# A change to a kernel

A Trainium2 kernel in raw Bass. Each change is traced through the code before it is run; then its result is given, and at the end why.

## The inputs

From the reference program:

~~~python
kernel_name = 'mk_adj_preln_d1_adj_r2_9de3f3'
_drawn_inputs = setup_inputs
def setup_inputs(seed: int=0):
    np.random.seed(seed)
    _w = jnp.asarray
    def _rec_inputs():
        import jax
        import jax.numpy as jnp
        _gk = jax.random.key(seed)
        x = -0.003407 + 1.001 * jax.random.normal(jax.random.fold_in(_gk, 1), (3327, 128), jnp.float32)
        _w = (1.0 + jnp.arange(3327, dtype=jnp.float32)) ** (-0.5)
        _w = _w / _w.mean()
        _pij = jnp.clip(0.00120228 * _w[:, None] * _w[None, :], 0.0, 1.0)
        _a = jax.random.uniform(jax.random.fold_in(_gk, 2), (3327, 3327)) < _pij
        _a = jnp.logical_or(_a, jnp.swapaxes(_a, -1, -2))
        _a = jnp.logical_or(_a, jnp.eye(3327, dtype=bool))
        _af = _a.astype(jnp.float32)
        _af = _af * jax.random.uniform(jax.random.fold_in(_gk, 3), (3327, 3327), jnp.float32, 0.05, 1)
        adj = _af
        return (x, adj)
    x, adj = _rec_inputs()
    def _L0_gnn_setup():
        import jax, jax.numpy as jnp
        import numpy as np
        N = 512
        IN_DIM = 128
        OUT_DIM = 128
        HEADS = 4
        def _gatv2_head(x, A_shape, w1, w2, a, Wlin):
            x1 = x @ w1
            x2 = x @ w2
            E = jax.nn.leaky_relu(x1[:, None, :] + x2[None, :, :], negative_slope=0.01)
            s = E @ a
            s = jnp.tanh(s / 8.0) * 8.0
            s = jnp.exp(s) * A_shape
            s = s / jnp.sum(s, axis=-1, keepdims=True)
            out = s @ x @ Wlin.T
            return jax.nn.leaky_relu(out, negative_slope=0.01)
        key = jax.random.key(seed)
        ks = jax.random.split(key, 7)
        x = jax.random.normal(ks[0], (N, IN_DIM), dtype=jnp.float32)
        A_shape = jax.random.uniform(ks[1], (N, N), dtype=jnp.float32)
        w1 = jax.random.normal(ks[2], (HEADS, IN_DIM, OUT_DIM), dtype=jnp.float32)
        w2 = jax.random.normal(ks[3], (HEADS, IN_DIM, OUT_DIM), dtype=jnp.float32)
        a = jax.random.normal(ks[4], (HEADS, OUT_DIM), dtype=jnp.float32)
        Wlin = jax.random.normal(ks[5], (HEADS, OUT_DIM, IN_DIM), dtype=jnp.float32) * (1.0 / np.sqrt(IN_DIM))
        w = jax.random.normal(ks[6], (OUT_DIM * HEADS, OUT_DIM), dtype=jnp.float32)
        return {'x': x, 'A_shape': A_shape, 'w1': w1, 'w2': w2, 'a': a, 'Wlin': Wlin, 'w': w}
    _L0_gnn_all = _L0_gnn_setup()
    _L0_gnn_in = {k: v for k, v in _L0_gnn_all.items() if k in ('w1', 'w2', 'a', 'Wlin', 'w')}
    del _L0_gnn_all
    return {'x': x, 'adj': adj, 'L0_gnn_w1': _L0_gnn_in['w1'], 'L0_gnn_w2': _L0_gnn_in['w2'], 'L0_gnn_a': _L0_gnn_in['a'], 'L0_gnn_Wlin': _L0_gnn_in['Wlin'], 'L0_gnn_w': _L0_gnn_in['w']}
def setup_inputs(seed=0):
    import zlib
    import numpy as np
    out = dict(_drawn_inputs(seed))
    spreads = {}
    factors = {}
    for name, (base, spread) in spreads.items():
        noise = np.random.default_rng([zlib.crc32(name.encode()), seed]).standard_normal(out[name].shape)
        drawn = base * np.exp(spread * noise) if base else spread * noise
        out[name] = jnp.asarray(drawn.astype(out[name].dtype))
    for name, factor in factors.items():
        out[name] = (out[name] * factor).astype(out[name].dtype)
    return out
~~~

## The kernel

This version passes the check below. Parts that the changes do not touch are left out, as marked.

~~~python
import concourse.bass as bass
from concourse import mybir
from contextlib import ExitStack
P = 128
def gatv2_kernel(nc, x, adj, w1, w2, a, wlin, w, out):
    f32, bf16 = mybir.dt.float32, mybir.dt.bfloat16
    u32, i32 = mybir.dt.uint32, mybir.dt.int32
    ALU, ACT, AX = mybir.AluOpType, mybir.ActivationFunctionType, mybir.AxisListType
    N, D = x.shape
    H = w1.shape[0]
    HD = H * D
    NB = (N + P - 1) // P
    LAST = N - P
    SEG = 8
    SW = (N + SEG - 1) // SEG
    NP = SEG * SW
    TOP = 8
    CAND = SEG * TOP
    RANKS = CAND // TOP
    PAIR = 2 * TOP
    REC = 20
    R_COL, R_KEYF, R_KEYU, R_BLK = 8, 16, 17, 18
    FIRST = 1
    CAP = FIRST + NB * P * RANKS * (SW // TOP)
    FILLERS = 5
    FAR = float(1 << 22)
    XW = HD + H
    TW = HD + H + D
    SLOPE = 0.01
    EPS = 1e-5
    ROUND = float(1 << 23)
    LO = 4
    assert NB % 2 == 0 and NB <= 32 and SW % TOP == 0 and CAP + FILLERS * P < FAR
    x1_dram = nc.dram_tensor("x1_table", (NB * P, XW), f32).ap()
    x2h_dram = nc.dram_tensor("x2h_table", (N, TW), f32).ap()
    list_dram = nc.dram_tensor("unit_list", (CAP + FILLERS * P, REC), f32).ap()
    ctx = ExitStack()
    with ctx:
        def sb(name, shape, dt):
            return ctx.enter_context(nc.sbuf_tensor(name, shape, dt))
        def pb(name, shape):
            return ctx.enter_context(nc.psum_tensor(name, shape, f32))
        def sem(name):
            return ctx.enter_context(nc.semaphore(name))
        ident = sb("ident", [P, P], f32)
        before = sb("before", [P, P], bf16)
        ones = sb("ones", [P, P], bf16)
        zeros = sb("zeros", [P, HD], bf16)
# ... lines 49 to 66 left out
        wlinT = sb("wlinT", [P, H, P], f32)
        w_sb = sb("w_sb", [P, H, P], f32)
        x_all = sb("x_all", [P, NB, D], f32)
# ... lines 70 to 74 left out
        adj_t = [sb(f"adj_t{v}", [P, NP], f32) for v in range(2)]
# ... lines 76 to 78 left out
        C_NEG, C_ROW, C_SEG = SEG, SEG + 1, SEG + 2
# ... lines 80 to 84 left out
        B_LO, M_LO, B_HI, M_HI, PER = range(5)
# ... lines 86 to 88 left out
        c_val = sb("c_val", [P, SEG, TOP], f32)
        c_idx = sb("c_idx", [P, SEG, TOP], u32)
        c_col = sb("c_col", [P, CAND], f32)
        key = sb("key", [P, CAND], f32)
# ... lines 93 to 98 left out
        top = sb("top", [P, 2, TOP], f32)
        match = sb("match", [P, PAIR, CAND], f32)
        far_top = sb("far_top", [P, 2, TOP], f32)
        rec_out = sb("rec_out", [P, 2, REC], f32)
# ... lines 103 to 112 left out
        rec = [sb(f"rec{u}", [P, REC], f32) for u in range(2)]
        adj_w = [sb(f"adj_w{u}", [P, TOP], f32) for u in range(2)]
        row_key = [sb(f"row_key{u}", [P, REC - R_KEYF], f32) for u in range(2)]
        ends = [sb(f"ends{u}", [1, 4], i32) for u in range(2)]
        x1_g = [sb(f"x1_g{u}", [P, XW], f32) for u in range(2)]
        g = [sb(f"g{u}", [P, TOP, TW], f32) for u in range(2)]
        h_g = [sb(f"h_g{u}", [P, TOP, D], f32) for u in range(2)]
# ... lines 120 to 127 left out
        onehot = [sb(f"onehot{z}", [P, P], f32) for z in range(2)]
        acc = sb("acc", [P, NB, HD + H], f32)
        x_norm = diag[:, 0:NB, :]
        x_sq = acc[:, :, 0:D]
        sign_dump = g[0][:].rearrange("p s c -> p (s c)")[:, 0:NP]
        den_inv = sb("den_inv", [P, 2, H], f32)
        y_t = sb("y_t", [P, 2, D], f32)
        mean_h = g[0][:].rearrange("p s c -> p (s c)")[:, 0:2 * HD].rearrange("p (v c) -> p v c", v=2)
        mean_hT = g[0][:].rearrange("p s c -> p (s c)")[:, 2 * HD:4 * HD]
        relu_T = g[1][:].rearrange("p s c -> p (s c)")[:, 0:2 * HD]
        leaky_T = g[1][:].rearrange("p s c -> p (s c)")[:, 2 * HD:4 * HD]
        banks = [pb(f"bank{i}", [P, 1024]) for i in range(4)]
        ps_t = banks[0][:, 0:512]
        ps_x1 = banks[0][:, 512:1024]
        ps_x2 = banks[1][:, 0:512]
        ps_xa = banks[1][:, 512:1024]
        ps_pos = banks[2][:, 0:512]
        ps_unit = banks[2][:, 512:1024]
        ps_row = [banks[3], banks[0]]
        s_x = sem("x_in")
        s_w = sem("weights_in")
        s_const = sem("constants_set")
        s_token = {e: sem(f"token_{e}") for e in ("sp", "act", "pe", "dve", "pool")}
# ... lines 151 to 174 left out
        s_rec_out = sem("records_out")
# ... lines 176 to 179 left out
        s_rec = [sem(f"records_in{u}") for u in range(2)]
        s_adj_w = [sem(f"adj_weights_in{u}") for u in range(2)]
        s_keys = [sem(f"row_keys_in{u}") for u in range(2)]
# ... lines 183 to 185 left out
        s_max_hi = sem("max_of_last_slots")
# ... lines 187 to 191 left out
        s_diag = sem("diagonals_ready")
# ... lines 193 to 198 left out
        s_mean = sem("means_ready")
        s_meanT_ps = sem("meansT_in_psum")
        s_meanT = sem("meansT_copied")
        s_lin_ps = sem("wlin_product_in_psum")
        s_relu = sem("relu_out_ready")
        s_lin = sem("leaky_out_ready")
        s_y_ps = sem("w_product_in_psum")
        s_y = sem("y_ready")
        s_out = sem("y_out")
        s_y_free = sem("y_left")
        RANGE_STEPS = 9
        SETUP_CONST = 14
        SETUP_W = 5 * 16
        def wait_turn(eng, who, s, value):
            eng.wait_ge(s, value)
            eng.sem_inc(s_token[who])
        def first_row(b):
            is_last = (b + (32 - (NB - 1))) >> 5
            row = b * P - is_last * (NB * P - N)
            return row.with_bounds(min_val=0, max_val=LAST)
        def next_block(k):
            return (k + 1).with_bounds(min_val=1, max_val=NB - 1)
        def tile_pairs(eng):
            n_units = eng.value_load(n_list[0:1, 0:1], min_val=0, max_val=CAP)
            n_tiles = (n_units + (P - 1)) >> 7
            return eng.snap((n_tiles + 3) >> 1)
        block = ctx.enter_context(nc.Block())
        @block.sync
        def _(sp):
            sp.dma_start(x_all[:, 0:NB - 1, :], x[0:(NB - 1) * P, :].rearrange("(b p) d -> p b d", p=P)).then_inc(s_x, 16)
            sp.dma_start(x_all[:, NB - 1, :], x[LAST:N, :]).then_inc(s_x, 16)
            sp.dma_start(w1_sb[:].rearrange("p (h o) -> p h o", h=H), w1.rearrange("h i o -> i h o")).then_inc(s_w, 16)
            sp.dma_start(w2_sb[:].rearrange("p (h o) -> p h o", h=H), w2.rearrange("h i o -> i h o")).then_inc(s_w, 16)
            sp.dma_start(a_sb[:], a.rearrange("(z h) o -> z (h o)", z=1).to_broadcast((P, HD))).then_inc(s_w, 16)
            sp.dma_start(wlin_sb[:], wlin.rearrange("h o i -> o h i")).then_inc(s_w, 16)
            sp.dma_start(w_sb[:], w.rearrange("(h o) n -> o h n", h=H)).then_inc(s_w, 16)
            with sp.Fori(0, NB // 2) as i:
                for v in range(2):
                    wait_turn(sp, "sp", s_adj_free, i * 2 + v + 1)
                    sp.dma_start(adj_t[v][:, 0:N], adj[bass.ds(first_row(i * 2 + v), P), :]).then_inc(s_adj[v], 16)
            sp.wait_ge(s_list, 1)
            n_pairs = tile_pairs(sp)
            for u in range(2):
                if u == 1:
                    sp.sem_inc(s_adj_w[u], 16)
                sp.sem_inc(s_keys[u], 32)
            sp.dma_start(rec[0][:], list_dram[FIRST:FIRST + P, :]).then_inc(s_rec[0], 16)
            with sp.Fori(0, n_pairs) as i:
                for u in range(2):
                    t = i * 2 + u
                    wait_turn(sp, "sp", s_max_hi, t + 1)
                    sp.dma_start(rec[1 - u][:], list_dram[bass.ds((t + 1) * P + FIRST, P), :]).then_inc(s_rec[1 - u], 16)
                    wait_turn(sp, "sp", s_prob, t + 1)
                    sp.dma_start(adj_w[u][:], list_dram[bass.ds(t * P + FIRST, P), 0:TOP]).then_inc(s_adj_w[u], 16)
                    wait_turn(sp, "sp", s_tile, t + 1)
                    sp.dma_start(row_key[u][:], list_dram[bass.ds(t * P + FIRST, P), R_KEYF:REC]).then_inc(s_keys[u], 16)
                    sp.dma_start(ends[u][:].bitcast(f32).rearrange("o (e z) -> o e z", z=2),
                                 list_dram[bass.ds(t * P + FIRST - 1, 2, P), R_BLK:REC]
                                 .rearrange("(o e) z -> o e z", o=1)).then_inc(s_keys[u], 16)
            for u in range(2):
                wait_turn(sp, "sp", s_rec[u], n_pairs * 16 + 16 * (1 - u))
                wait_turn(sp, "sp", s_adj_w[u], n_pairs * 16 + 16 * u)
                wait_turn(sp, "sp", s_keys[u], n_pairs * 32 + 32)
            with sp.Fori(0, NB // 2) as i:
                wait_turn(sp, "sp", s_y, i + 1)
                for v in range(2):
                    sp.dma_start(out[bass.ds(first_row(i * 2 + v), P), :], y_t[:, v, :]).then_inc(s_out, 16)
                    wait_turn(sp, "sp", s_out, (i * 2 + v + 1) * 16)
                sp.sem_inc(s_y_free, 1)
            sp.wait_ge(s_out, NB * 16)
        @block.gpsimd
        def _(pool):
            def const(ins):
                ins.then_inc(s_const, 1)
            def iota(t, pattern, base=0, mult=0):
                return pool.iota(t, pattern, base=base, channel_multiplier=mult, allow_small_or_imprecise_dtypes=True)
            const(pool.memset(ident[:], 0.0))
# ... lines 276 to 322 left out
                pool.memset(ends[u][:], 0)
                pool.memset(unit_den[u][:], 0.0)
            for z in range(2):
                pool.dma_start(list_dram[0:1, z * (REC // 2):(z + 1) * (REC // 2)],
                               zeros[0:1, 0:REC].bitcast(f32)).then_inc(s_rec_out, 16)
            with pool.Fori(0, NB // 2) as i:
                for v in range(2):
                    b = i * 2 + v
                    wait_turn(pool, "pool", s_row_cnt, b + 1)
                    pool.partition_all_reduce(most[v][:], count_max[v][:], P,
                                              bass.bass_isa.ReduceOp.max).then_inc(s_range, 1)
                    wait_turn(pool, "pool", s_range, b * RANGE_STEPS + 1)
                    pool.tensor_tensor(n_steps[0][:], most[v][0:1, :], per_step[:], ALU.mult).then_inc(s_range, 1)
# ... lines 336 to 380 left out
            def gather(u, slots, s):
                for k in slots:
                    pool.indirect_dma_start(g[u][:, k, :], None, x2h_dram, bass.IndirectOffsetOnAxis(
                        ap=rec[u][:, R_COL + k:R_COL + k + 1].bitcast(u32), axis=0), bounds_check=N - 1,
                        oob_is_err=False).then_inc(s, 16)
            def gather_lo(u):
                pool.indirect_dma_start(x1_g[u][:], None, x1_dram, bass.IndirectOffsetOnAxis(
                    ap=rec[u][:, R_KEYU:R_KEYU + 1].bitcast(u32), axis=0), bounds_check=NB * P - 1,
                    oob_is_err=False).then_inc(s_g_lo[u], 16)
                gather(u, range(LO), s_g_lo[u])
# ... lines 391 to 405 left out
        def _(act):
# ... lines 407 to 415 left out
            with act.Fori(0, NB // 2) as i:
                for v in range(2):
# ... lines 418 to 441 left out
                    wait_turn(act, "act", s_tab_out[1 - v], i * 32 + 32)
                    act.dma_start(x1_dram[bass.ds(b * P, P), :], x1_t[v][:]).then_inc(s_tab_out[v], 16)
                    act.dma_start(x2h_dram[bass.ds(first_row(b), P), :], x2h_t[v][:]).then_inc(s_tab_out[v], 16)
            act.wait_ge(s_list, 1)
            n_pairs = tile_pairs(act)
            with act.Fori(0, n_pairs) as i:
                for u in range(2):
                    t = i * 2 + u
                    wait_turn(act, "act", s_unit_ps, t + 1)
                    nc.scalar.activation(unit_sum[:], ps_unit, ACT.Copy).then_inc(s_unit, 1)
                    wait_turn(act, "act", s_g_lo[u], (i + 1) * (16 * (LO + 1)))
                    wait_turn(act, "act", s_g_hi[u], (i + 1) * (16 * (TOP - LO)))
                    nc.scalar.activation(h_g[u][:], g[u][:, :, XW:TW], ACT.Copy).then_inc(s_h_g, 1)
                    wait_turn(act, "act", s_prob, t + 2)
                    for k in range(TOP):
                        for h in range(H):
                            last = nc.scalar.activation(diag[:, k * H + h, :], ident[:], ACT.Copy,
                                                        scale=prob[:, k, h:h + 1])
                        last.then_inc(s_diag, 1)
                    wait_turn(act, "act", s_score, t + 2)
                    nc.scalar.activation(e_tanh[:], score[:].rearrange("p s h -> p (s h)"), ACT.Tanh, scale=0.125)
                    act.drain()
                    nc.scalar.activation(e_exp[:], e_tanh[:], ACT.Exp, scale=8.0).then_inc(s_exp, 1)
            def copy_means(i):
                for v in range(2):
                    wait_turn(act, "act", s_meanT_ps, i * 2 + v + 1)
                    nc.scalar.activation(
                        mean_hT.rearrange("p (h v r) -> p h v r", h=H, v=2)[:, :, v, :],
                        (ps_t if v == 0 else ps_x1).rearrange("p (h r) -> p h r", h=H), ACT.Copy).then_inc(s_meanT, 1)
            def relu(i):
                wait_turn(act, "act", s_lin_ps, i + 1)
                nc.scalar.activation(relu_T, banks[1][:], ACT.Relu, scale=1.0 - SLOPE).then_inc(s_relu, 1)
            copy_means(0)
            with act.Fori(0, NB // 2 - 1) as i:
                relu(i)
                copy_means(i + 1)
            relu(NB // 2 - 1)
        @block.tensor
        def _(pe):
            pe.wait_ge(s_const, SETUP_CONST)
            pe.wait_ge(s_w, SETUP_W)
            for h in range(H):
                last = nc.tensor.transpose(ps_x1[:, h * P:(h + 1) * P], wlin_sb[:, h, :], ident[:])
            last.then_inc(s_wlinT_ps, 1)
            nc.tensor.matmul(ps_unit, zeros[:, 0:P], zeros[:], start=True, stop=True).then_inc(s_unit_ps, 1)
            pe.wait_ge(s_wlinT, 1)
# ... lines 488 to 508 left out
            def to_rows(n, z=0):
                if z == 0:
                    wait_turn(pe, "pe", s_row_used, n + 1)
                wait_turn(pe, "pe", s_hot, n + 1)
                nc.tensor.matmul(ps_row[z][:, 0:HD], onehot[z][:], unit_sum[:], start=True, stop=True)
                nc.tensor.matmul(ps_row[z][:, HD:HD + H], onehot[z][:], unit_den[u][:], start=True,
                                 stop=True).then_inc(s_row, 1)
            with pe.Fori(0, n_pairs) as i:
                for u in range(2):
                    t = i * 2 + u
                    wait_turn(pe, "pe", s_keys[u], i * 32 + 32)
                    lo = pe.value_load(ends[u][0:1, 0:1], min_val=0, max_val=NB - 1)
                    hi = pe.value_load(ends[u][0:1, 2:3], min_val=0, max_val=NB - 1)
                    wait_turn(pe, "pe", s_unit, t + 1)
                    to_rows(t + lo)
                    with pe.If(hi > lo):
# ... lines 525 to 528 left out
                    for k in range(TOP):
                        wait_turn(pe, "pe", s_diag, t * TOP + (TOP + k + 1))
                        for h in range(H):
                            last = nc.tensor.matmul(ps_unit[:, h * P:(h + 1) * P], diag[:, k * H + h, :],
                                                    h_g[1 - u][:, k, :], start=(k == 0 and h == 0),
                                                    stop=(k == TOP - 1), skip_group_check=True)
                    last.then_inc(s_unit_ps, 1)
            def means_transposed(i):
                wait_turn(pe, "pe", s_mean, i + 1)
                for v in range(2):
                    for h in range(H):
                        last = nc.tensor.transpose((ps_t if v == 0 else ps_x1)[:, h * P:(h + 1) * P],
                                                   mean_h[:, v, h * P:(h + 1) * P], ident[:])
                    last.then_inc(s_meanT_ps, 1)
            def times_wlin(i):
                wait_turn(pe, "pe", s_meanT, i * 2 + 2)
                for h in range(H):
                    last = nc.tensor.matmul(banks[1][:, 2 * h * P:2 * (h + 1) * P], wlinT[:, h, :],
                                            mean_hT[:, 2 * h * P:2 * (h + 1) * P], start=True, stop=True)
                last.then_inc(s_lin_ps, 1)
            def times_w(i):
                wait_turn(pe, "pe", s_lin, i + 1)
                for v in range(2):
                    for h in range(H):
                        last = nc.tensor.matmul(ps_pos[:, v * P:(v + 1) * P],
                                                leaky_T[:, (2 * h + v) * P:(2 * h + v + 1) * P], w_sb[:, h, :],
                                                start=(h == 0), stop=(h == H - 1))
                last.then_inc(s_y_ps, 1)
            means_transposed(0)
            with pe.Fori(0, NB // 2 - 1) as i:
                times_wlin(i)
                means_transposed(i + 1)
                times_w(i)
            times_wlin(NB // 2 - 1)
            times_w(NB // 2 - 1)
        @block.vector
        def _(dve):
            V = nc.vector
            V.memset(x1_g[0][:], 0.0).then_inc(s_row_used, 1)
            V.memset(x1_g[1][:], 0.0).then_inc(s_max_hi, 1)
            V.memset(base[:], float(FIRST)).then_inc(s_prob, 1)
            V.memset(onehot[0][:], 0.0).then_inc(s_y_free, 1)
            V.memset(prob[:], 0.0).then_inc(s_score, 1)
            V.memset(score[:], 0.0).then_inc(s_h_g, 1)
            V.memset(linear[:], 0.0).then_inc(s_exp, 1)
            V.memset(n_unit[:], 0.0).then_inc(s_diag, TOP)
            dve.wait_ge(s_x, 32)
            V.tensor_reduce(row_sum[:], x_all[:], AX.X, ALU.add)
# ... lines 577 to 600 left out
            def search(v, between=None, meanwhile=None):
                for s in range(SEG):
                    V.max(c_val[:, s, :], adj_t[v][:, s:NP:SEG])
                    if between and s == SEG // 4:
                        between()
                dve.drain()
                for s in range(SEG):
                    V.max_index(c_idx[:, s, :], c_val[:, s, :], adj_t[v][:, s:NP:SEG])
                loaded = meanwhile() if meanwhile else None
                dve.drain()
                return loaded
            def count_units(n):
                V.scalar_tensor_tensor(c_col[:], c_idx[:].rearrange("p s e -> p (s e)"), float(SEG),
                                       seg_no[:].rearrange("p s e -> p (s e)"), ALU.mult, ALU.add)
                V.tensor_scalar(nonzero[:], c_val[:].rearrange("p s e -> p (s e)"), 0.0, 0.0, ALU.not_equal,
                                ALU.add, accum_out=n_cand[:])
                dve.drain()
                V.tensor_tensor(key[:], nonzero[:], c_col[:], ALU.mult)
                V.tensor_scalar(unit_flag[:], thresh[:], n_cand[:], 0.0, ALU.is_lt, ALU.add, accum_out=n_unit[:])
                V.scalar_tensor_tensor(far_pos[:], thresh[:], n_cand[:], far8[:], ALU.is_ge, ALU.mult)
                dve.drain()
                V.tensor_copy(n_unit16[:], n_unit[:]).then_inc(s_units, 1)
            def record_pair(m, q, n):
# ... lines 624 to 633 left out
                dve.drain()
                V.max(top[:, 1, :], keys_left[:])
                dve.drain()
                V.tensor_scalar(far_top[:], top[:], 0.0, FAR, ALU.is_equal, ALU.mult)
                dve.drain()
                wait_turn(dve, "dve", s_rec_left, m + 1)
                V.scalar_tensor_tensor(rec_out[:, :, R_COL:R_KEYF].bitcast(u32), far_top[:], -1.0, top[:],
                                       ALU.add, ALU.add)
                if isinstance(q, int):
                    wait_turn(dve, "dve", s_pos_ps, n + 1)
                    V.tensor_tensor(base_row[:], base[:], ps_pos[:, 0:1], ALU.add)
                    V.tensor_tensor(base[:], base[:], ps_pos[:, 1:2], ALU.add)
                    dve.drain()
                    V.scalar_tensor_tensor(pos_all[:], far_pos[:], base_row[:], rank_no[:], ALU.add, ALU.add)
                    dve.drain()
                for k in range(2):
                    for e in range(TOP):
                        V.scalar_tensor_tensor(match[:, k * TOP + e, :], key[:], top[:, k, e:e + 1],
                                               c_val[:].rearrange("p s e -> p (s e)"), ALU.is_equal, ALU.mult,
                                               accum_out=rec_out[:, k, e:e + 1])
                V.tensor_copy(pos[:], pos_all[:, 0:2] if isinstance(q, int) else pos_all[:, bass.ds(q * 2, 2)])
                dve.drain().then_inc(s_scatter, 1)
            def record_units(n, m, per_batch):
                count_units(n)
                record_pair(m, 0, n)
                with dve.If(per_batch > 1):
                    with dve.Fori(1, per_batch) as q:
                        record_pair(m + q, q, n)
# ... lines 662 to 664 left out
                    def row_maxima():
                        wait_turn(dve, "dve", s_cnt, b + 1)
                        V.tensor_reduce(counts[v][:, C_SEG:C_SEG + 1], counts[v][:, 0:C_ROW], AX.X, ALU.max)
                        dve.drain()
                        V.scalar_tensor_tensor(count_max[v][:], counts[v][:, C_ROW:C_SEG + 1], 1.0, limits[:],
                                               ALU.max, ALU.min).then_inc(s_row_cnt, 1)
                    def load_range():
                        wait_turn(dve, "dve", s_cum, b + 1)
                        return (dve.value_load(cum[v][0:1, B_LO:B_LO + 1], min_val=0, max_val=CAP),
                                dve.value_load(cum[v][0:1, B_HI:B_HI + 1], min_val=1, max_val=CAP),
                                dve.value_load(cum[v][0:1, M_LO:M_LO + 1], min_val=0, max_val=CAP),
                                dve.value_load(cum[v][0:1, PER:PER + 1], min_val=1, max_val=RANKS // 2))
# ... lines 677 to 692 left out
            def half(u, lo, hi, what):
                z = g[u][:, lo:hi, 0:HD]
                if what == "max":
                    return V.tensor_tensor(z, z, x1_g[u][:, None, 0:HD].to_broadcast((P, hi - lo, HD)), ALU.max)
                if what == "mult":
                    return V.tensor_tensor(z, z, a_sb[:, None, :].to_broadcast((P, hi - lo, HD)), ALU.mult)
                return V.tensor_reduce(score[:, lo:hi, :], z.rearrange("p s (h d) -> p s h d", h=H), AX.X, ALU.add)
            def mark_rows(k, z=0):
                V.scalar_tensor_tensor(onehot[z][:], col_no[:], block_row[:, bass.ds(k, 1)],
                                       row_key[u][:, 0:1].to_broadcast((P, P)), ALU.add, ALU.is_equal).then_inc(s_hot, 1)
            def add_rows(n, k, z=0):
                wait_turn(dve, "dve", s_row, n + 1)
                V.tensor_tensor(acc[:, k, :], acc[:, k, :], ps_row[z][:, 0:HD + H], ALU.add).then_inc(s_row_used, 1)
            with dve.Fori(0, n_pairs) as i:
                for u in range(2):
                    t = i * 2 + u
                    wait_turn(dve, "dve", s_g_lo[u], (i + 1) * (16 * (LO + 1)))
                    half(u, 0, LO, "max").then_inc(s_max_lo, 1)
                    wait_turn(dve, "dve", s_keys[u], i * 32 + 32)
                    lo = dve.value_load(ends[u][0:1, 0:1], min_val=0, max_val=NB - 1)
                    hi = dve.value_load(ends[u][0:1, 2:3], min_val=0, max_val=NB - 1)
                    wait_turn(dve, "dve", s_exp, t + 1)
                    wait_turn(dve, "dve", s_adj_w[1 - u], (i + 1) * 16)
                    wait_turn(dve, "dve", s_diag, t * TOP + TOP)
                    V.tensor_tensor(prob[:], e_exp[:].rearrange("p (s h) -> p s h", h=H),
                                    adj_w[1 - u][:, :, None].to_broadcast((P, TOP, H)), ALU.mult)
# ... lines 719 to 736 left out
                                add_rows(t + k, k)
                    dve.drain().then_inc(s_tile, 1)
                    half(u, LO, TOP, "sum")
                    wait_turn(dve, "dve", s_mul_lo, t + 1)
                    half(u, 0, LO, "sum")
                    dve.drain()
                    V.tensor_tensor(score[:], score[:], linear[:], ALU.add).then_inc(s_score, 1)
            wait_turn(dve, "dve", s_g_lo[0], n_pairs * (16 * (LO + 1)) + 16 * (LO + 1))
            wait_turn(dve, "dve", s_g_hi[0], n_pairs * (16 * (TOP - LO)) + 16 * (TOP - LO))
            dve.drain()
            def means(i):
                pair = acc[:, bass.ds(i * 2, 2), :]
                V.reciprocal(den_inv[:], pair[:, :, HD:HD + H])
                dve.drain()
                for v in range(2):
                    V.tensor_tensor(mean_h[:, v, :].rearrange("p (h d) -> p h d", h=H),
                                    pair[:, v, 0:HD].rearrange("p (h d) -> p h d", h=H),
                                    den_inv[:, v, :, None].to_broadcast((P, H, D)), ALU.mult)
                dve.drain().then_inc(s_mean, 1)
            def leaky(i):
                wait_turn(dve, "dve", s_relu, i + 1)
                V.scalar_tensor_tensor(leaky_T, banks[1][:], SLOPE, relu_T, ALU.mult, ALU.add).then_inc(s_lin, 1)
            def result(i):
                wait_turn(dve, "dve", s_y_free, i + 1)
                wait_turn(dve, "dve", s_y_ps, i + 1)
                V.tensor_tensor(y_t[:], ps_pos[:, 0:2 * D].rearrange("p (v d) -> p v d", v=2),
                                x_all[:, bass.ds(i * 2, 2), :], ALU.add).then_inc(s_y, 1)
            means(0)
            with dve.Fori(0, NB // 2 - 1) as i:
                leaky(i)
                means(i + 1)
                result(i)
            leaky(NB // 2 - 1)
            result(NB // 2 - 1)
_INS = ["x", "adj", "L0_gnn_w1", "L0_gnn_w2", "L0_gnn_a", "L0_gnn_Wlin", "L0_gnn_w"]
def kernel(**inputs):
    import numpy as _np
    import concourse.bacc as _bacc
    from concourse import mybir as _mybir
    from concourse.bass_utils import run_bass_kernel_spmd as _run
    nc = _bacc.Bacc("TRN2", target_bir_lowering=False, num_devices=1)
    arrays, args = {}, []
    for name in _INS:
        arr = _np.ascontiguousarray(inputs[name])
        arrays[f"in_{name}"] = arr
        args.append(nc.dram_tensor(f"in_{name}", arr.shape, _mybir.dt.from_np(arr.dtype), kind="ExternalInput").ap())
    args.append(nc.dram_tensor("out_0", inputs["x"].shape, _mybir.dt.float32, kind="ExternalOutput").ap())
    gatv2_kernel(nc, *args)
    r = _run(nc, [arrays], core_ids=[0])
    return r.results[0]["out_0"]
~~~

## The check

Each version is built for the chip and then run in the instruction-level simulator with its race detector on. The run must end, and the outputs must be finite and agree with the reference within bounds. A version can fail by a data race, a semaphore race, a deadlock, NaN or inf, wrong values, a read of memory that it has not written, or a refusal by the build. The simulator fills memory that was never written with NaN and refuses most reads of bytes that still belong to an earlier tile.

## Change 1, to the kernel above

~~~diff
--- before.py
+++ after.py
@@ -20,20 +20,21 @@
     PAIR = 2 * TOP
     REC = 20
     R_COL, R_KEYF, R_KEYU, R_BLK = 8, 16, 17, 18
-    FIRST = 1
+    FIRST = P + 1
     CAP = FIRST + NB * P * RANKS * (SW // TOP)
-    FILLERS = 5
+    FILLERS = 6
     FAR = float(1 << 22)
     XW = HD + H
     TW = HD + H + D
     SLOPE = 0.01
     EPS = 1e-5
     ROUND = float(1 << 23)
+    COPY_AFTER, WLIN_AFTER, RELU_AFTER = 1, 2, 4
     LO = 4
     assert NB % 2 == 0 and NB <= 32 and SW % TOP == 0 and CAP + FILLERS * P < FAR
     x1_dram = nc.dram_tensor("x1_table", (NB * P, XW), f32).ap()
     x2h_dram = nc.dram_tensor("x2h_table", (N, TW), f32).ap()
-    list_dram = nc.dram_tensor("unit_list", (CAP + FILLERS * P, REC), f32).ap()
+    list_dram = nc.dram_tensor("unit_list", (CAP + (FILLERS + 2) * P, REC), f32).ap()
     ctx = ExitStack()
     with ctx:
         def sb(name, shape, dt):
@@ -113,7 +114,7 @@
         rec = [sb(f"rec{u}", [P, REC], f32) for u in range(2)]
         adj_w = [sb(f"adj_w{u}", [P, TOP], f32) for u in range(2)]
         row_key = [sb(f"row_key{u}", [P, REC - R_KEYF], f32) for u in range(2)]
-        ends = [sb(f"ends{u}", [1, 4], i32) for u in range(2)]
+        ends = [sb(f"ends{u}", [1, 6], i32) for u in range(2)]
         x1_g = [sb(f"x1_g{u}", [P, XW], f32) for u in range(2)]
         g = [sb(f"g{u}", [P, TOP, TW], f32) for u in range(2)]
         h_g = [sb(f"h_g{u}", [P, TOP, D], f32) for u in range(2)]
@@ -130,12 +131,12 @@
         x_norm = diag[:, 0:NB, :]
         x_sq = acc[:, :, 0:D]
         sign_dump = g[0][:].rearrange("p s c -> p (s c)")[:, 0:NP]
-        den_inv = sb("den_inv", [P, 2, H], f32)
-        y_t = sb("y_t", [P, 2, D], f32)
-        mean_h = g[0][:].rearrange("p s c -> p (s c)")[:, 0:2 * HD].rearrange("p (v c) -> p v c", v=2)
-        mean_hT = g[0][:].rearrange("p s c -> p (s c)")[:, 2 * HD:4 * HD]
-        relu_T = g[1][:].rearrange("p s c -> p (s c)")[:, 0:2 * HD]
-        leaky_T = g[1][:].rearrange("p s c -> p (s c)")[:, 2 * HD:4 * HD]
+        den_inv = sb("den_inv", [P, H], f32)
+        y_t = sb("y_t", [P, D], f32)
+        mean_h = adj_t[0][:, 0:HD]
+        mean_hT = adj_t[0][:, HD:2 * HD]
+        relu_T = adj_t[0][:, 2 * HD:3 * HD]
+        leaky_T = adj_t[0][:, 3 * HD:4 * HD]
         banks = [pb(f"bank{i}", [P, 1024]) for i in range(4)]
         ps_t = banks[0][:, 0:512]
         ps_x1 = banks[0][:, 512:1024]
@@ -144,6 +145,9 @@
         ps_pos = banks[2][:, 0:512]
         ps_unit = banks[2][:, 512:1024]
         ps_row = [banks[3], banks[0]]
+        ps_meanT = banks[1][:, 0:HD]
+        ps_lin = banks[1][:, HD:2 * HD]
+        ps_y = banks[2][:, 0:D]
         s_x = sem("x_in")
         s_w = sem("weights_in")
         s_const = sem("constants_set")
@@ -205,7 +209,6 @@
         s_y_ps = sem("w_product_in_psum")
         s_y = sem("y_ready")
         s_out = sem("y_out")
-        s_y_free = sem("y_left")
         RANGE_STEPS = 9
         SETUP_CONST = 14
         SETUP_W = 5 * 16
@@ -222,6 +225,20 @@
             n_units = eng.value_load(n_list[0:1, 0:1], min_val=0, max_val=CAP)
             n_tiles = (n_units + (P - 1)) >> 7
             return eng.snap((n_tiles + 3) >> 1)
+        def load_ends(eng, u, n):
+            return [eng.value_load(ends[u][0:1, 2 * z:2 * z + 1], min_val=0, max_val=NB - 1) for z in range(n)]
+        def all_but_last(eng, begin, end, step):
+            with eng.If(end - begin > 1):
+                with eng.Fori(begin, end - 1) as k:
+                    step(k, k + 1)
+        def only_last(eng, begin, end, step):
+            with eng.If(end > begin):
+                done = end.with_bounds(min_val=1, max_val=NB - 1)
+                step((done - 1).with_bounds(min_val=0, max_val=NB - 2), done)
+        def from_then_on(eng, step):
+            begin = eng.value_load(ends[0][0:1, 0:1], min_val=0, max_val=NB - 1)
+            with eng.Fori(begin, NB) as k:
+                step(k, k + 1)
         block = ctx.enter_context(nc.Block())
         @block.sync
         def _(sp):
@@ -236,36 +253,40 @@
                 for v in range(2):
                     wait_turn(sp, "sp", s_adj_free, i * 2 + v + 1)
                     sp.dma_start(adj_t[v][:, 0:N], adj[bass.ds(first_row(i * 2 + v), P), :]).then_inc(s_adj[v], 16)
+            def store(k, done):
+                wait_turn(sp, "sp", s_y, done)
+                wait_turn(sp, "sp", s_out, done * 16)
+                sp.dma_start(out[bass.ds(first_row(k), P), :], y_t[:]).then_inc(s_out, 16)
             sp.wait_ge(s_list, 1)
             n_pairs = tile_pairs(sp)
             for u in range(2):
                 if u == 1:
                     sp.sem_inc(s_adj_w[u], 16)
                 sp.sem_inc(s_keys[u], 32)
-            sp.dma_start(rec[0][:], list_dram[FIRST:FIRST + P, :]).then_inc(s_rec[0], 16)
+                sp.dma_start(rec[u][:], list_dram[FIRST + u * P:FIRST + (u + 1) * P, :]).then_inc(s_rec[u], 16)
+            sp.sem_inc(s_out, 16)
             with sp.Fori(0, n_pairs) as i:
                 for u in range(2):
                     t = i * 2 + u
-                    wait_turn(sp, "sp", s_max_hi, t + 1)
-                    sp.dma_start(rec[1 - u][:], list_dram[bass.ds((t + 1) * P + FIRST, P), :]).then_inc(s_rec[1 - u], 16)
                     wait_turn(sp, "sp", s_prob, t + 1)
                     sp.dma_start(adj_w[u][:], list_dram[bass.ds(t * P + FIRST, P), 0:TOP]).then_inc(s_adj_w[u], 16)
+                    wait_turn(sp, "sp", s_keys[u], i * 32 + 32)
+                    begin, end = load_ends(sp, u, 2)
+                    all_but_last(sp, begin, end, store)
+                    wait_turn(sp, "sp", s_max_hi, t + 2)
+                    sp.dma_start(rec[u][:], list_dram[bass.ds((t + 2) * P + FIRST, P), :]).then_inc(s_rec[u], 16)
                     wait_turn(sp, "sp", s_tile, t + 1)
                     sp.dma_start(row_key[u][:], list_dram[bass.ds(t * P + FIRST, P), R_KEYF:REC]).then_inc(s_keys[u], 16)
                     sp.dma_start(ends[u][:].bitcast(f32).rearrange("o (e z) -> o e z", z=2),
-                                 list_dram[bass.ds(t * P + FIRST - 1, 2, P), R_BLK:REC]
+                                 list_dram[bass.ds(t * P + (FIRST - 1 - P), 3, P), R_BLK:REC]
                                  .rearrange("(o e) z -> o e z", o=1)).then_inc(s_keys[u], 16)
+                    only_last(sp, begin, end, store)
             for u in range(2):
-                wait_turn(sp, "sp", s_rec[u], n_pairs * 16 + 16 * (1 - u))
+                wait_turn(sp, "sp", s_rec[u], n_pairs * 16 + 16)
                 wait_turn(sp, "sp", s_adj_w[u], n_pairs * 16 + 16 * u)
                 wait_turn(sp, "sp", s_keys[u], n_pairs * 32 + 32)
-            with sp.Fori(0, NB // 2) as i:
-                wait_turn(sp, "sp", s_y, i + 1)
-                for v in range(2):
-                    sp.dma_start(out[bass.ds(first_row(i * 2 + v), P), :], y_t[:, v, :]).then_inc(s_out, 16)
-                    wait_turn(sp, "sp", s_out, (i * 2 + v + 1) * 16)
-                sp.sem_inc(s_y_free, 1)
-            sp.wait_ge(s_out, NB * 16)
+            from_then_on(sp, store)
+            sp.wait_ge(s_out, NB * 16 + 16)
         @block.gpsimd
         def _(pool):
             def const(ins):
@@ -323,8 +344,7 @@
                 pool.memset(ends[u][:], 0)
                 pool.memset(unit_den[u][:], 0.0)
             for z in range(2):
-                pool.dma_start(list_dram[0:1, z * (REC // 2):(z + 1) * (REC // 2)],
-                               zeros[0:1, 0:REC].bitcast(f32)).then_inc(s_rec_out, 16)
+                pool.dma_start(list_dram[z * P:z * P + 1, :], zeros[0:1, 0:2 * REC].bitcast(f32)).then_inc(s_rec_out, 16)
             with pool.Fori(0, NB // 2) as i:
                 for v in range(2):
                     b = i * 2 + v
@@ -442,6 +462,12 @@
                     wait_turn(act, "act", s_tab_out[1 - v], i * 32 + 32)
                     act.dma_start(x1_dram[bass.ds(b * P, P), :], x1_t[v][:]).then_inc(s_tab_out[v], 16)
                     act.dma_start(x2h_dram[bass.ds(first_row(b), P), :], x2h_t[v][:]).then_inc(s_tab_out[v], 16)
+            def copy_mean(k, done):
+                wait_turn(act, "act", s_meanT_ps, done)
+                nc.scalar.activation(mean_hT, ps_meanT, ACT.Copy).then_inc(s_meanT, 1)
+            def relu(k, done):
+                wait_turn(act, "act", s_lin_ps, done)
+                nc.scalar.activation(relu_T, ps_lin, ACT.Relu, scale=1.0 - SLOPE).then_inc(s_relu, 1)
             act.wait_ge(s_list, 1)
             n_pairs = tile_pairs(act)
             with act.Fori(0, n_pairs) as i:
@@ -452,30 +478,25 @@
                     wait_turn(act, "act", s_g_lo[u], (i + 1) * (16 * (LO + 1)))
                     wait_turn(act, "act", s_g_hi[u], (i + 1) * (16 * (TOP - LO)))
                     nc.scalar.activation(h_g[u][:], g[u][:, :, XW:TW], ACT.Copy).then_inc(s_h_g, 1)
+                    wait_turn(act, "act", s_keys[u], i * 32 + 32)
+                    begin, end = load_ends(act, u, 2)
+                    all_but_last(act, begin, end, lambda k, done: (copy_mean(k, done), relu(k, done)))
                     wait_turn(act, "act", s_prob, t + 2)
                     for k in range(TOP):
                         for h in range(H):
                             last = nc.scalar.activation(diag[:, k * H + h, :], ident[:], ACT.Copy,
                                                         scale=prob[:, k, h:h + 1])
                         last.then_inc(s_diag, 1)
+                        if k == COPY_AFTER:
+                            only_last(act, begin, end, copy_mean)
+                        if k == RELU_AFTER:
+                            only_last(act, begin, end, relu)
                     wait_turn(act, "act", s_score, t + 2)
                     nc.scalar.activation(e_tanh[:], score[:].rearrange("p s h -> p (s h)"), ACT.Tanh, scale=0.125)
                     act.drain()
                     nc.scalar.activation(e_exp[:], e_tanh[:], ACT.Exp, scale=8.0).then_inc(s_exp, 1)
-            def copy_means(i):
-                for v in range(2):
-                    wait_turn(act, "act", s_meanT_ps, i * 2 + v + 1)
-                    nc.scalar.activation(
-                        mean_hT.rearrange("p (h v r) -> p h v r", h=H, v=2)[:, :, v, :],
-                        (ps_t if v == 0 else ps_x1).rearrange("p (h r) -> p h r", h=H), ACT.Copy).then_inc(s_meanT, 1)
-            def relu(i):
-                wait_turn(act, "act", s_lin_ps, i + 1)
-                nc.scalar.activation(relu_T, banks[1][:], ACT.Relu, scale=1.0 - SLOPE).then_inc(s_relu, 1)
-            copy_means(0)
-            with act.Fori(0, NB // 2 - 1) as i:
-                relu(i)
-                copy_means(i + 1)
-            relu(NB // 2 - 1)
+            wait_turn(act, "act", s_keys[0], n_pairs * 32 + 32)
+            from_then_on(act, lambda k, done: (copy_mean(k, done), relu(k, done)))
         @block.tensor
         def _(pe):
             pe.wait_ge(s_const, SETUP_CONST)
@@ -513,12 +534,34 @@
                 nc.tensor.matmul(ps_row[z][:, 0:HD], onehot[z][:], unit_sum[:], start=True, stop=True)
                 nc.tensor.matmul(ps_row[z][:, HD:HD + H], onehot[z][:], unit_den[u][:], start=True,
                                  stop=True).then_inc(s_row, 1)
+            def mean_transposed(k, done):
+                wait_turn(pe, "pe", s_mean, done)
+                for h in range(H):
+                    last = nc.tensor.transpose(ps_meanT[:, h * P:(h + 1) * P], mean_h[:, h * P:(h + 1) * P], ident[:])
+                last.then_inc(s_meanT_ps, 1)
+            def times_wlin(k, done):
+                wait_turn(pe, "pe", s_meanT, done)
+                for h in range(H):
+                    last = nc.tensor.matmul(ps_lin[:, h * P:(h + 1) * P], wlinT[:, h, :],
+                                            mean_hT[:, h * P:(h + 1) * P], start=True, stop=True)
+                last.then_inc(s_lin_ps, 1)
+            def times_w(k, done):
+                wait_turn(pe, "pe", s_lin, done)
+                for h in range(H):
+                    last = nc.tensor.matmul(ps_y, leaky_T[:, h * P:(h + 1) * P], w_sb[:, h, :],
+                                            start=(h == 0), stop=(h == H - 1))
+                last.then_inc(s_y_ps, 1)
+            def whole_block(k, done):
+                mean_transposed(k, done)
+                times_wlin(k, done)
+                times_w(k, done)
             with pe.Fori(0, n_pairs) as i:
                 for u in range(2):
                     t = i * 2 + u
                     wait_turn(pe, "pe", s_keys[u], i * 32 + 32)
-                    lo = pe.value_load(ends[u][0:1, 0:1], min_val=0, max_val=NB - 1)
-                    hi = pe.value_load(ends[u][0:1, 2:3], min_val=0, max_val=NB - 1)
+                    begin, lo, hi = load_ends(pe, u, 3)
+                    all_but_last(pe, begin, lo, whole_block)
+                    only_last(pe, begin, lo, mean_transposed)
                     wait_turn(pe, "pe", s_unit, t + 1)
                     to_rows(t + lo)
                     with pe.If(hi > lo):
@@ -532,42 +575,19 @@
                             last = nc.tensor.matmul(ps_unit[:, h * P:(h + 1) * P], diag[:, k * H + h, :],
                                                     h_g[1 - u][:, k, :], start=(k == 0 and h == 0),
                                                     stop=(k == TOP - 1), skip_group_check=True)
+                        if k == WLIN_AFTER:
+                            only_last(pe, begin, lo, times_wlin)
                     last.then_inc(s_unit_ps, 1)
-            def means_transposed(i):
-                wait_turn(pe, "pe", s_mean, i + 1)
-                for v in range(2):
-                    for h in range(H):
-                        last = nc.tensor.transpose((ps_t if v == 0 else ps_x1)[:, h * P:(h + 1) * P],
-                                                   mean_h[:, v, h * P:(h + 1) * P], ident[:])
-                    last.then_inc(s_meanT_ps, 1)
-            def times_wlin(i):
-                wait_turn(pe, "pe", s_meanT, i * 2 + 2)
-                for h in range(H):
-                    last = nc.tensor.matmul(banks[1][:, 2 * h * P:2 * (h + 1) * P], wlinT[:, h, :],
-                                            mean_hT[:, 2 * h * P:2 * (h + 1) * P], start=True, stop=True)
-                last.then_inc(s_lin_ps, 1)
-            def times_w(i):
-                wait_turn(pe, "pe", s_lin, i + 1)
-                for v in range(2):
-                    for h in range(H):
-                        last = nc.tensor.matmul(ps_pos[:, v * P:(v + 1) * P],
-                                                leaky_T[:, (2 * h + v) * P:(2 * h + v + 1) * P], w_sb[:, h, :],
-                                                start=(h == 0), stop=(h == H - 1))
-                last.then_inc(s_y_ps, 1)
-            means_transposed(0)
-            with pe.Fori(0, NB // 2 - 1) as i:
-                times_wlin(i)
-                means_transposed(i + 1)
-                times_w(i)
-            times_wlin(NB // 2 - 1)
-            times_w(NB // 2 - 1)
+                    only_last(pe, begin, lo, times_w)
+            wait_turn(pe, "pe", s_keys[0], n_pairs * 32 + 32)
+            from_then_on(pe, whole_block)
         @block.vector
         def _(dve):
             V = nc.vector
             V.memset(x1_g[0][:], 0.0).then_inc(s_row_used, 1)
             V.memset(x1_g[1][:], 0.0).then_inc(s_max_hi, 1)
             V.memset(base[:], float(FIRST)).then_inc(s_prob, 1)
-            V.memset(onehot[0][:], 0.0).then_inc(s_y_free, 1)
+            V.memset(onehot[0][:], 0.0)
             V.memset(prob[:], 0.0).then_inc(s_score, 1)
             V.memset(score[:], 0.0).then_inc(s_h_g, 1)
             V.memset(linear[:], 0.0).then_inc(s_exp, 1)
@@ -634,8 +654,12 @@
                 dve.drain()
                 V.max(top[:, 1, :], keys_left[:])
                 dve.drain()
+                V.tensor_tensor(match[:], top[:].rearrange("p k e -> p (k e)")[:, :, None].to_broadcast((P, PAIR, CAND)),
+                                key[:, None, :].to_broadcast((P, PAIR, CAND)), ALU.is_equal)
                 V.tensor_scalar(far_top[:], top[:], 0.0, FAR, ALU.is_equal, ALU.mult)
                 dve.drain()
+                V.tensor_tensor(match[:], match[:], c_val[:].rearrange("p (z s) e -> p z (s e)", z=1)
+                                .to_broadcast((P, PAIR, CAND)), ALU.mult)
                 wait_turn(dve, "dve", s_rec_left, m + 1)
                 V.scalar_tensor_tensor(rec_out[:, :, R_COL:R_KEYF].bitcast(u32), far_top[:], -1.0, top[:],
                                        ALU.add, ALU.add)
@@ -645,12 +669,8 @@
                     V.tensor_tensor(base[:], base[:], ps_pos[:, 1:2], ALU.add)
                     dve.drain()
                     V.scalar_tensor_tensor(pos_all[:], far_pos[:], base_row[:], rank_no[:], ALU.add, ALU.add)
-                    dve.drain()
-                for k in range(2):
-                    for e in range(TOP):
-                        V.scalar_tensor_tensor(match[:, k * TOP + e, :], key[:], top[:, k, e:e + 1],
-                                               c_val[:].rearrange("p s e -> p (s e)"), ALU.is_equal, ALU.mult,
-                                               accum_out=rec_out[:, k, e:e + 1])
+                dve.drain()
+                V.tensor_reduce(rec_out[:, :, 0:TOP], match[:].rearrange("p (k e) c -> p k e c", k=2), AX.X, ALU.add)
                 V.tensor_copy(pos[:], pos_all[:, 0:2] if isinstance(q, int) else pos_all[:, bass.ds(q * 2, 2)])
                 dve.drain().then_inc(s_scatter, 1)
             def record_units(n, m, per_batch):
@@ -703,14 +723,34 @@
             def add_rows(n, k, z=0):
                 wait_turn(dve, "dve", s_row, n + 1)
                 V.tensor_tensor(acc[:, k, :], acc[:, k, :], ps_row[z][:, 0:HD + H], ALU.add).then_inc(s_row_used, 1)
+            def average(k, done):
+                V.reciprocal(den_inv[:], acc[:, bass.ds(k, 1), HD:HD + H].rearrange("p z h -> p (z h)"))
+                dve.drain()
+                V.tensor_tensor(mean_h.rearrange("p (h d) -> p h d", h=H),
+                                acc[:, bass.ds(k, 1), 0:HD].rearrange("p z (h d) -> p (z h) d", h=H),
+                                den_inv[:, :, None].to_broadcast((P, H, D)), ALU.mult)
+                dve.drain().then_inc(s_mean, 1)
+            def leaky(k, done):
+                wait_turn(dve, "dve", s_relu, done)
+                V.scalar_tensor_tensor(leaky_T, ps_lin, SLOPE, relu_T, ALU.mult, ALU.add).then_inc(s_lin, 1)
+            def result(k, done):
+                wait_turn(dve, "dve", s_y_ps, done)
+                wait_turn(dve, "dve", s_out, done * 16)
+                V.tensor_tensor(y_t[:], ps_y, x_all[:, bass.ds(k, 1), :].rearrange("p z d -> p (z d)"),
+                                ALU.add).then_inc(s_y, 1)
+            def whole_block(k, done):
+                average(k, done)
+                leaky(k, done)
+                result(k, done)
             with dve.Fori(0, n_pairs) as i:
                 for u in range(2):
                     t = i * 2 + u
                     wait_turn(dve, "dve", s_g_lo[u], (i + 1) * (16 * (LO + 1)))
                     half(u, 0, LO, "max").then_inc(s_max_lo, 1)
                     wait_turn(dve, "dve", s_keys[u], i * 32 + 32)
-                    lo = dve.value_load(ends[u][0:1, 0:1], min_val=0, max_val=NB - 1)
-                    hi = dve.value_load(ends[u][0:1, 2:3], min_val=0, max_val=NB - 1)
+                    begin, lo, hi = load_ends(dve, u, 3)
+                    all_but_last(dve, begin, lo, whole_block)
+                    only_last(dve, begin, lo, average)
                     wait_turn(dve, "dve", s_exp, t + 1)
                     wait_turn(dve, "dve", s_adj_w[1 - u], (i + 1) * 16)
                     wait_turn(dve, "dve", s_diag, t * TOP + TOP)
@@ -737,37 +777,17 @@
                                 add_rows(t + k, k)
                     dve.drain().then_inc(s_tile, 1)
                     half(u, LO, TOP, "sum")
+                    only_last(dve, begin, lo, leaky)
                     wait_turn(dve, "dve", s_mul_lo, t + 1)
                     half(u, 0, LO, "sum")
                     dve.drain()
                     V.tensor_tensor(score[:], score[:], linear[:], ALU.add).then_inc(s_score, 1)
+                    only_last(dve, begin, lo, result)
             wait_turn(dve, "dve", s_g_lo[0], n_pairs * (16 * (LO + 1)) + 16 * (LO + 1))
             wait_turn(dve, "dve", s_g_hi[0], n_pairs * (16 * (TOP - LO)) + 16 * (TOP - LO))
             dve.drain()
-            def means(i):
-                pair = acc[:, bass.ds(i * 2, 2), :]
-                V.reciprocal(den_inv[:], pair[:, :, HD:HD + H])
-                dve.drain()
-                for v in range(2):
-                    V.tensor_tensor(mean_h[:, v, :].rearrange("p (h d) -> p h d", h=H),
-                                    pair[:, v, 0:HD].rearrange("p (h d) -> p h d", h=H),
-                                    den_inv[:, v, :, None].to_broadcast((P, H, D)), ALU.mult)
-                dve.drain().then_inc(s_mean, 1)
-            def leaky(i):
-                wait_turn(dve, "dve", s_relu, i + 1)
-                V.scalar_tensor_tensor(leaky_T, banks[1][:], SLOPE, relu_T, ALU.mult, ALU.add).then_inc(s_lin, 1)
-            def result(i):
-                wait_turn(dve, "dve", s_y_free, i + 1)
-                wait_turn(dve, "dve", s_y_ps, i + 1)
-                V.tensor_tensor(y_t[:], ps_pos[:, 0:2 * D].rearrange("p (v d) -> p v d", v=2),
-                                x_all[:, bass.ds(i * 2, 2), :], ALU.add).then_inc(s_y, 1)
-            means(0)
-            with dve.Fori(0, NB // 2 - 1) as i:
-                leaky(i)
-                means(i + 1)
-                result(i)
-            leaky(NB // 2 - 1)
-            result(NB // 2 - 1)
+            wait_turn(dve, "dve", s_keys[0], n_pairs * 32 + 32)
+            from_then_on(dve, whole_block)
 _INS = ["x", "adj", "L0_gnn_w1", "L0_gnn_w2", "L0_gnn_a", "L0_gnn_Wlin", "L0_gnn_w"]
 def kernel(**inputs):
     import numpy as _np
~~~

### Trace

1. Hunks in order.
   - Constants: `FIRST` 1→129, `FILLERS` 5→6, and the list grows to `CAP + (FILLERS + 2) * P`.
   - `ends[u]` goes to six words. `mean_h`, `mean_hT`, `relu_T`, `leaky_T` move from `g` into `adj_t[0]`. `ps_meanT` and `ps_lin` take the halves of `banks[1]`, and `ps_y` takes the first half of `banks[2]`. `s_y_free` goes.
   - Helpers `load_ends`, `all_but_last`, `only_last`, `from_then_on` are new.
   - SP: `rec[u]` prefetched two tiles ahead, three `ends` rows, stores inside the loop.
   - Pool: zero rows 0 and P.
   - ACT, PE, DVE: per-block epilogue inside the tile loop.
   - `record_pair`: sixteen fused ops become two broadcasts and a reduce.

2. List rows. Iteration t loads `ends` rows `t*P + 0`, `+P`, `+2P`. With FIRST=129, tile t ends at row `(t+2)*P`, so the words are the last blocks of tiles t-2, t-1 and t. For t=0 these are rows 0, 128, 256. Rows 0 and 128 come from `list_dram[z * P:z * P + 1, :]`, whose source is 40 bf16 = 20 f32 = REC. Rows 1..127 are never loaded. The count on `s_rec_out` stays 32.

3. Do the longer prefetches fit? Iterations run to at most `n_tiles + 2`, and `rec` reads tile t+2, ending at `(n_tiles + 5) * P + 129`. With n_tiles bounded by `(CAP+127)>>7`, that is at most CAP+7P, inside CAP+8P. For real counts the highest row is below n_units+897, and six fillers starting after 129+n_units reach n_units+897. The lines forming `n_list` and writing the fillers are left out, so only the arithmetic can be checked.

4. Block accounting. Iteration t uses `ends` loaded at t-2, hence begin=end(t-4), lo=end(t-3), hi=end(t-2). It adds rows of tile t-2, so blocks below lo were complete after iteration t-1, whose `dve.drain().then_inc(s_tile, 1)` closes the writes to `acc`. Trips 0 and 1 read memset zeros, so nothing runs. The last trip 2n-1 finishes blocks below end(2n-4). Afterwards `ends[0]`, from t=2n-2, gives begin=end(2n-4): the next block. The filler records' block value is left out.

5. `record_pair`, partly left out. The first broadcast writes `match` [128,16,64], a drain follows, then the multiply by `c_val`. The drain moved out of the `if` precedes the reduce into `rec_out[:, :, 0:TOP]`, shape [128,2,8]. `wait_turn(dve, "dve", s_rec_left, m + 1)` still precedes the `rec_out` writes. This closes.

6. `rec` reuse. `rec[u]` holds tile t until the maxima of t. `s_max_hi` starts at 1, so `t + 2` means tile t's last maxima are done, which needs its gathers. Totals: 16 before the loop plus 16 per pair for both u, matching `n_pairs * 16 + 16`.

7. Can the epilogue deadlock? Take one finished block, done=1.
   - DVE averages before prob; PE transposes; ACT signals diagonals k=0,1 and copies; PE finishes k=1 and runs `times_wlin`; ACT does k=2..4 and `relu`.
   - DVE `leaky` follows `s_tile`; PE `times_w` follows its k loop; DVE `result` waits `s_out` at 16, given by `sp.sem_inc(s_out, 16)`; SP stores after issuing `row_key` and `ends`.
   - With several blocks, PE, ACT, DVE and SP each run the whole blocks in the same order. ACT first waits for tile t's gathers and PE's previous tile, neither of which follows from this epilogue on the printed lines. No cycle appears.

8. Epilogue memory. `adj_t[0]` has 3328 columns and 2048 are used; the search phase ends before. The next average on DVE follows `result`, which waited for PE's last matmul of the block, so `mean_h`, `mean_hT`, `relu_T` and `leaky_T` are free. On `ps_lin`, ACT reads first and DVE only after `s_relu`. The Trainium skill's PSUM page demands that guard, since two readers on one bank and quadrant collide. `ps_unit` lies in another 2 KiB bank than `ps_y`. `y_t` is guarded by `s_out` at `done * 16`. The merge of a size-1 `z` in `acc` with `(h d)` has no stride problem in meaning.

9. Who else reads `ends[u]`? SP and ACT now read it too. SP overwrites it in iteration t after `wait_turn(sp, "sp", s_tile, t + 1)`. Are all iteration-t reads finished by then?
   - SP reads it itself earlier, closed by its own order.
   - DVE loads before its `s_tile` drain: closed.
   - PE loads before `to_rows`, and DVE's `add_rows` waits `s_row`: closed.
   - ACT runs `wait_turn(act, "act", s_keys[u], i * 32 + 32)` and `load_ends(act, u, 2)` after its `s_unit` and `s_h_g` increments.

10. Follow ACT for t=0. Its first signal after the load is `s_diag` (iteration t), then possibly `s_meanT` and `s_relu`, then `s_exp`. DVE's printed waits before `s_tile` need `s_exp >= t + 1` and `s_diag >= t * TOP + TOP`, both met by iteration t-1 (memsets for t=0). PE's row products need `s_unit >= t + 1`, which ACT raises before the load. `s_prob`, `s_max_hi` and `s_tile` come from DVE work needing no later ACT signal on the printed lines. When begin=end, as in trips 0 and 1, `all_but_last` and `only_last` add no waits. So SP's DMA into `ends[u]` has no printed chain from ACT's read.

11. Could another path order it? SP's `s_keys` wait is on its own DMAs. PE's diagonal matmuls do depend on ACT's later `s_diag`, but they follow `to_rows`, and `s_tile` needs only `s_row`. DVE's `leaky`, waiting on `s_relu`, comes after `s_tile`. DVE lines between prob and `add_rows` are partly left out; a wait there on this trip's `s_diag` would order it, but none is printed. The Trainium skill's overview says engines run independently and synchronise only through semaphores, so likely lateness of SP gives no order.

12. The same gap touches `s_keys[u]`: ACT's wait is also unordered against SP's next increments. The value only grows and 32 is already there, so the wait still passes; the exposed bytes are the graver matter. If ACT read late it could also take new block numbers and disagree with PE.

13. Forecast: the epilogue chain and counts hold, while the new ACT load of `ends[u]` lacks an order against SP's reload from the first trip on. A data race is the likeliest first failure; a semaphore race on `s_keys` ranks after it, and values depending on filler blocks last.

Verdict before the run: it fails with a data race (chance of passing: 27 in 100).

### Result

The version failed with a data race.

~~~text
RaceCondition: Single-core race (core 0)
WRITE(ends0) without proper synchronization with prior op READ(ends0) which is Activation_sequencer instruction #915, but this WRITE is only synchronized with Activation_sequencer instructions through #907. The current op is SDMA packets on HWDGE queue of SP (qSPDynamicHW) engines 0,1,2 (#38 on engine 0).
Prior Instruction I-1071 : ACT TensorLoad out=[R[Activation_tmp_load_ends0_1070]] in=[dt.int32@ends0_set:[[6, 1], [1, 1]]] 
Current Instruction I-224 :  SP DMACopy out=[dt.float32@ends0_set:[[6, 1], [2, 3], [1, 2]], R64[SP_bcreg0_lo:SP_bcreg0_hi]] in=[dt.float32@unit_list_set:R[SP_tmp_222][[2560, 3], [1, 1], [1, 2]], R64[SP_bcreg0_lo:SP_bcreg0_hi]] queue=qSPDynamicHW mode=Copy oob_is_err=True cce_op=AluOpType.bypass single_packet=False ant_dge_precooked=False  update:S[row_keys_in0]+=16
~~~

## Trying a fix

Steps 9 to 11 found this fault. The message's READ, Activation_sequencer #915 (I-1071), is the load of `ends0` by `load_ends(act, u, 2)`; the WRITE, I-224, is SP's reload. SP's order reaches only ACT #907, so the load must precede `s_unit`, which already leads through `s_row` to `s_tile`.

~~~diff
--- before.py
+++ after.py
@@ -474,4 +474,6 @@
                 for u in range(2):
                     t = i * 2 + u
+                    wait_turn(act, "act", s_keys[u], i * 32 + 32)
+                    begin, end = load_ends(act, u, 2)
                     wait_turn(act, "act", s_unit_ps, t + 1)
                     nc.scalar.activation(unit_sum[:], ps_unit, ACT.Copy).then_inc(s_unit, 1)
@@ -479,6 +481,4 @@
                     wait_turn(act, "act", s_g_hi[u], (i + 1) * (16 * (TOP - LO)))
                     nc.scalar.activation(h_g[u][:], g[u][:, :, XW:TW], ACT.Copy).then_inc(s_h_g, 1)
-                    wait_turn(act, "act", s_keys[u], i * 32 + 32)
-                    begin, end = load_ends(act, u, 2)
                     all_but_last(act, begin, end, lambda k, done: (copy_mean(k, done), relu(k, done)))
                     wait_turn(act, "act", s_prob, t + 2)
~~~

ACT now loads before it raises `s_unit`; PE's row products wait for that, DVE's `add_rows` waits for `s_row`, and SP reloads after `s_tile`. The wait on `s_keys[u]` gains the same order. No count or space changes, and the keys come from SP's trip t-2, so no cycle is added. The remaining risk is a second fault in the epilogue, such as a left-out reader of `adj_t[0]` or the filler block values; a pass is likelier. Chance of passing: 79 in 100.

The patched version passed the check.

The run confirms that the load placed before `s_unit` orders ACT's read ahead of SP's reload; it was not run on a chip. The patch cures the fault. ACT's copies into `unit_sum` and `h_g[u]` now also wait for `s_keys[u]`, which gives up some freedom to run ahead. Loading between the `s_unit_ps` wait and the `unit_sum` copy would serve as well. The try's "must precede `s_unit`" is too strong: an added wait of SP, before the reload, on a signal that ACT raises after the load would give the order too. The `s_keys[u]` wait needed no added order: SP already waits for `i * 32 + 32` before its next increments.

## Why change 1 failed

The deciding rule is the Trainium skill's overview: engines synchronise only through semaphores. A reload is therefore safe only when the issuing engine's waits lead back, directly or through other engines, to a signal that each reader on another engine raises after its read; the issuing engine's own earlier loads are closed by its program order. Before the change the printed readers of `ends` were PE and DVE, and the `s_tile` wait covered both. A chip would be exposed too: a late ACT could take later block numbers (not run).

The trace in hindsight. The forecast of a data race was right, and steps 9 and 10 decided it.

Step 1 errs in "`ps_y` takes the first half of `banks[2]`": `banks[2][:, 0:D]` is only the first 128 of its 1024 columns, inside that half, and nothing later depends on it.

Step 7 errs in "PE finishes k=1 and runs `times_wlin`": `WLIN_AFTER` is 2, so it runs after k=2. ACT signals k=2 before waiting in `relu`, so no cycle follows.

Step 11's "comes after `s_tile`" fails in trips with end - begin > 1: `leaky` inside `whole_block` waits on `s_relu` before `s_tile`, which orders such trips.

Step 12's `s_keys` gap is no semaphore race, so step 13 ranks a risk that was not there. SP runs `wait_turn(sp, "sp", s_keys[u], i * 32 + 32)` itself before its next increments, and an increment that a wait did not count is safe when it follows the ones that the wait counted.

The patched version's pass settles, for the simulator and these inputs, the doubts of steps 3, 4 and 13 on left-out filler lines. Step 11 rested in part on left-out DVE lines. The message does not say which trip.

To carry over. When a change adds an engine, other than the one that issues the reload, as reader of a buffer that a DMA reloads, check that the reload is issued after a wait that leads, directly or through other engines, to a signal that the new reader raises after its read, and try the trips where optional work is skipped.
